# Layer-0 aggregation: a quarter of the odd groups' one-hot encoding moved from the Scalar engine to the Vector engine, with block addresses computed one group ahead

A Trainium2 kernel in raw Bass, reviewed for correctness before it was run.

## The reference

~~~python
import numpy as np
import jax
import jax.numpy as jnp
def _softmax(x, axis=-1):
    return jax.nn.softmax(x, axis=axis)
def _gelu(x):
    return jax.nn.gelu(x, approximate=True)
def _silu(x):
    return jax.nn.silu(x)
def _sigmoid(x):
    return jax.nn.sigmoid(x)
def _layernorm(x, axis=-1, eps=1e-05):
    m = jnp.mean(x, axis=axis, keepdims=True)
    v = jnp.var(x, axis=axis, keepdims=True)
    return (x - m) / jnp.sqrt(v + eps)
def _scatter_add(tgt, idx, src, axis=0):
    return tgt.at[idx].add(src)
def _segment_sum(src, seg, n):
    return jax.ops.segment_sum(src, seg, n)
kernel_name = 'mk_gnn_resnorm_d2_gnn_r8_3cdf98'
def setup_inputs(seed: int=0):
    np.random.seed(seed)
    _w = jnp.asarray
    def _rec_inputs():
        import jax
        import jax.numpy as jnp
        _gk = jax.random.key(seed)
        x = -0.0003713 + 1 * jax.random.normal(jax.random.fold_in(_gk, 1), (12500, 256), jnp.float32)
        src = jax.random.randint(jax.random.fold_in(_gk, 2), (200000,), 0, 12500, jnp.int32)
        dst = jax.random.randint(jax.random.fold_in(_gk, 3), (200000,), 0, 12500, jnp.int32)
        _o = jnp.argsort(dst, stable=True)
        src = src[_o]
        dst = dst[_o]
        edge_type_64 = jax.random.randint(jax.random.fold_in(_gk, 12), (200000,), 0, 64, jnp.int32)
        return (x, src, dst, edge_type_64)
    x, src, dst, edge_type_64 = _rec_inputs()
    def _L0_gnn_setup():
        import jax, jax.numpy as jnp
        import numpy as np
        N_NODES = 6250
        N_EDGES = 62500
        IN_DIM = 256
        HID = 64
        HEADS = 4
        N_REL = 64
        key = jax.random.key(seed)
        ks = jax.random.split(key, 16)
        s = 0.02
        return {'node_features': jax.random.normal(ks[0], (N_NODES, IN_DIM), jnp.float32), 'edge_index': jax.random.randint(ks[1], (2, N_EDGES), 0, N_NODES, jnp.int32), 'edge_relations': jax.random.randint(ks[2], (N_EDGES,), 0, N_REL, jnp.int32), 'query_emb': jax.random.normal(ks[3], (IN_DIM,), jnp.float32), 'Wq': jax.random.normal(ks[4], (IN_DIM, HID * HEADS), jnp.float32) * s, 'bq': jnp.zeros((HID * HEADS,), jnp.float32), 'Wk': jax.random.normal(ks[5], (IN_DIM, HID * HEADS), jnp.float32) * s, 'bk': jnp.zeros((HID * HEADS,), jnp.float32), 'Wv': jax.random.normal(ks[6], (IN_DIM, HID * HEADS), jnp.float32) * s, 'bv': jnp.zeros((HID * HEADS,), jnp.float32), 'rel_w': jax.random.normal(ks[7], (N_REL, HID), jnp.float32) * s, 'Wo': jax.random.normal(ks[8], (HID * HEADS, IN_DIM), jnp.float32) * s, 'bo': jnp.zeros((IN_DIM,), jnp.float32), 'gamma': jnp.ones((IN_DIM,), jnp.float32), 'beta': jnp.zeros((IN_DIM,), jnp.float32)}
    _L0_gnn_all = _L0_gnn_setup()
    _L0_gnn_in = {k: v for k, v in _L0_gnn_all.items() if k in ('query_emb', 'Wq', 'bq', 'Wk', 'bk', 'Wv', 'bv', 'rel_w', 'Wo', 'bo', 'gamma', 'beta')}
    del _L0_gnn_all
    def _L1_gnn_setup():
        import jax, jax.numpy as jnp
        import numpy as np
        N = 1250
        E = 40000
        D = 256
        key = jax.random.key(seed)
        ks = jax.random.split(key, 10)
        s = 1.0 / np.sqrt(D)
        return {'x0': jax.random.normal(ks[0], (N, D), jnp.float32), 'edge_index': jax.random.randint(ks[1], (2, E), 0, N, jnp.int32), 'W1': jax.random.normal(ks[2], (D, D), jnp.float32) * s, 'b1': jax.random.normal(ks[3], (D,), jnp.float32) * s, 'W2': jax.random.normal(ks[4], (D, D), jnp.float32) * s, 'b2': jax.random.normal(ks[5], (D,), jnp.float32) * s, 'wa1': jax.random.normal(ks[6], (D,), jnp.float32) * s, 'ba1': jax.random.normal(ks[7], (1,), jnp.float32) * s, 'wa2': jax.random.normal(ks[8], (D,), jnp.float32) * s, 'ba2': jax.random.normal(ks[9], (1,), jnp.float32) * s}
    _L1_gnn_all = _L1_gnn_setup()
    _L1_gnn_in = {k: v for k, v in _L1_gnn_all.items() if k in ('W1', 'b1', 'W2', 'b2', 'wa1', 'ba1', 'wa2', 'ba2')}
    del _L1_gnn_all
    return {'x': x, 'src': src, 'dst': dst, 'edge_type_64': edge_type_64, 'L0_gnn_query_emb': _L0_gnn_in['query_emb'], 'L0_gnn_Wq': _L0_gnn_in['Wq'], 'L0_gnn_bq': _L0_gnn_in['bq'], 'L0_gnn_Wk': _L0_gnn_in['Wk'], 'L0_gnn_bk': _L0_gnn_in['bk'], 'L0_gnn_Wv': _L0_gnn_in['Wv'], 'L0_gnn_bv': _L0_gnn_in['bv'], 'L0_gnn_rel_w': _L0_gnn_in['rel_w'], 'L0_gnn_Wo': _L0_gnn_in['Wo'], 'L0_gnn_bo': _L0_gnn_in['bo'], 'L0_gnn_gamma': _L0_gnn_in['gamma'], 'L0_gnn_beta': _L0_gnn_in['beta'], 'L1_gnn_W1': _L1_gnn_in['W1'], 'L1_gnn_b1': _L1_gnn_in['b1'], 'L1_gnn_W2': _L1_gnn_in['W2'], 'L1_gnn_b2': _L1_gnn_in['b2'], 'L1_gnn_wa1': _L1_gnn_in['wa1'], 'L1_gnn_ba1': _L1_gnn_in['ba1'], 'L1_gnn_wa2': _L1_gnn_in['wa2'], 'L1_gnn_ba2': _L1_gnn_in['ba2']}
def reference(x, src, dst, edge_type_64, L0_gnn_query_emb, L0_gnn_Wq, L0_gnn_bq, L0_gnn_Wk, L0_gnn_bk, L0_gnn_Wv, L0_gnn_bv, L0_gnn_rel_w, L0_gnn_Wo, L0_gnn_bo, L0_gnn_gamma, L0_gnn_beta, L1_gnn_W1, L1_gnn_b1, L1_gnn_W2, L1_gnn_b2, L1_gnn_wa1, L1_gnn_ba1, L1_gnn_wa2, L1_gnn_ba2):
    import jax
    import jax.numpy as jnp
    def _L0_gnn_ref(node_features, edge_index, edge_relations, query_emb, Wq, bq, Wk, bk, Wv, bv, rel_w, Wo, bo, gamma, beta):
        import jax, jax.numpy as jnp
        import numpy as np
        N_NODES = 6250
        N_EDGES = 62500
        IN_DIM = 256
        HID = 64
        HEADS = 4
        N_REL = 64
        N = node_features.shape[0]
        D = rel_w.shape[1]
        H = Wq.shape[1] // D
        enh = node_features + 0.1 * query_emb[None, :]
        Q = (enh @ Wq + bq).reshape(N, H, D)
        K = (enh @ Wk + bk).reshape(N, H, D)
        V = (enh @ Wv + bv).reshape(N, H, D)
        src, dst = (edge_index[0], edge_index[1])
        rel = rel_w[edge_relations]
        mod_k = K[src] + 0.2 * rel[:, None, :]
        scores = jnp.einsum('ehd,ehd->eh', Q[dst], mod_k) / D ** 0.5
        seg_max = jax.ops.segment_max(scores, dst, num_segments=N)
        ex = jnp.exp(scores - seg_max[dst])
        denom = jax.ops.segment_sum(ex, dst, num_segments=N)
        w = ex / denom[dst]
        agg = jax.ops.segment_sum(w[:, :, None] * V[src], dst, num_segments=N)
        deg = jax.ops.segment_sum(jnp.ones((src.shape[0],), jnp.float32), dst, num_segments=N)
        msgs = jnp.where(deg[:, None, None] > 0, agg, V)
        out = msgs.reshape(N, H * D) @ Wo + bo
        x = out + node_features
        mu = jnp.mean(x, axis=-1, keepdims=True)
        var = jnp.var(x, axis=-1, keepdims=True)
        return (x - mu) / jnp.sqrt(var + 1e-05) * gamma + beta
    def _L1_gnn_ref(x0, edge_index, W1, b1, W2, b2, wa1, ba1, wa2, ba2):
        import jax, jax.numpy as jnp
        import numpy as np
        N = 1250
        E = 40000
        D = 256
        n = x0.shape[0]
        leaky = lambda v: jax.nn.leaky_relu(v, 0.2)
        x0_i = leaky(x0 @ W1 + b1)
        x0_j = leaky(x0 @ W2 + b2)
        a1 = x0_i @ wa1 + ba1[0]
        a2 = x0_j @ wa2 + ba2[0]
        row, col = (edge_index[0], edge_index[1])
        att = jax.nn.sigmoid(a1[row] + a2[col])
        msg = att[:, None] * x0_j[col]
        out = jax.ops.segment_sum(msg, row, num_segments=n)
        return out + x0
    edge_index = jnp.stack([src, dst])
    x = _layernorm(x + _L0_gnn_ref(x, edge_index, edge_type_64, L0_gnn_query_emb, L0_gnn_Wq, L0_gnn_bq, L0_gnn_Wk, L0_gnn_bk, L0_gnn_Wv, L0_gnn_bv, L0_gnn_rel_w, L0_gnn_Wo, L0_gnn_bo, L0_gnn_gamma, L0_gnn_beta), axis=-1)
    x = _layernorm(x + _L1_gnn_ref(x, edge_index, L1_gnn_W1, L1_gnn_b1, L1_gnn_W2, L1_gnn_b2, L1_gnn_wa1, L1_gnn_ba1, L1_gnn_wa2, L1_gnn_ba2), axis=-1)
    return x
_drawn_inputs = setup_inputs
def setup_inputs(seed=0):
    import zlib
    import numpy as np
    out = dict(_drawn_inputs(seed))
    spreads = {'L0_gnn_bq': (0.0, 0.8),
     'L0_gnn_bk': (0.0, 2.0),
     'L0_gnn_bv': (0.0, 0.1),
     'L0_gnn_bo': (0.0, 0.1),
     'L0_gnn_gamma': (1.0, 0.2),
     'L0_gnn_beta': (0.0, 0.1)}
    factors = {'L0_gnn_query_emb': 5.262,
     'L0_gnn_Wq': 8.0,
     'L0_gnn_Wk': 8.0,
     'L0_gnn_Wv': 2.92,
     'L0_gnn_rel_w': 64.0,
     'L1_gnn_b1': 8.0}
    for name, (base, spread) in spreads.items():
        noise = np.random.default_rng([zlib.crc32(name.encode()), seed]).standard_normal(out[name].shape)
        drawn = base * np.exp(spread * noise) if base else spread * noise
        out[name] = jnp.asarray(drawn.astype(out[name].dtype))
    for name, factor in factors.items():
        out[name] = (out[name] * factor).astype(out[name].dtype)
    return out
~~~

## The kernel before

This version passed the check below.

Parts that the change does not touch are left out, as marked.

~~~python
import concourse.bass as bass
from concourse import mybir
from contextlib import ExitStack
fp32 = mybir.dt.float32
bf16 = mybir.dt.bfloat16
i32 = mybir.dt.int32
ALU = mybir.AluOpType
ACT = mybir.ActivationFunctionType
AX = mybir.AxisListType
P = 128
N = 12500
E = 200000
D = 256
H = 4
DH = D // H
R = 64
NB = -(-N // P)
LAST_ROWS = N - (NB - 1) * P
T = -(-E // P)
U = 4
V = 4
TURN = U * V
LAG = 2
RING = 32
LANDING = RING // U
TG = -(-T // U)
LEAD = 5
ATT_RING = 8
KV_RING = 5
SPREAD = 3
X_RING = 6
DEEP = 10
G = -(-(T + NB - 1) // TURN) * V
QUARTER = G // 4
S = G * U
BANKS = -(-S // 512)
C = S // P
AW = D + H
XW = D + 4
LOGN = 18
FREE = 11
F = (1 << LOGN) // P
NODE_BITS = 14
NODE_MASK = (1 << NODE_BITS) - 1
KEY_BIAS = 1 << 30
PAD_NODE = NB * P - 1
EPS = 1e-5
LOWEST = -1.0e30
# ... lines 49 to 59 left out
MERGES, MERGED_AT, MERGED_IN = plan_merges()
# ... lines 61 to 86 left out
def early(b, n=2):
    return isinstance(b, int) and b < n
def skewed(eng, stages, step=None):
    deepest = max(lag for lag, _ in stages)
    first = -(-(deepest + 4) // 4) * 4
# ... lines 92 to 107 left out
def rows_of(b):
    return LAST_ROWS if isinstance(b, int) and b == NB - 1 else P
def blocks_of(nc, eng, places, g):
    at = (g % QUARTER) * U
    return nc.values_load_multi_w_load_instructions(
# ... lines 113 to 119 left out
def gnn_kernel(nc, x, src, dst, edge_type, query, wq, bq, wk, bk, wv, bv, rel_w, wo, bo, gamma, beta,
               w1, b1, w2, b2, wa1, ba1, wa2, ba2, out):
    with ExitStack() as ctx:
        def sb(name, shape, dt=fp32):
            return ctx.enter_context(nc.sbuf_tensor(name, shape, dt))
        def dram(name, shape, dt=fp32):
            return nc.dram_tensor(name, shape, dt, kind="Internal").ap()
# ... lines 127 to 142 left out
        with ExitStack() as layer0:
            t["other0"] = layer0.enter_context(nc.sbuf_tensor("other0", [P, S], i32))
            t["places0"] = layer0.enter_context(nc.sbuf_tensor("places0", [P, S // 4], i32))
            t["score"] = layer0.enter_context(nc.sbuf_tensor("score", [P, S * H], fp32))
            t["keys"] = [layer0.enter_context(nc.sbuf_tensor(f"keys{u}", [P, F], i32)) for u in range(2)]
            t["two_signs"] = layer0.enter_context(nc.sbuf_tensor("two_signs", [P, 8], fp32))
# ... lines 149 to 160 left out
        with ExitStack() as middle:
            t["score"] = middle.enter_context(nc.sbuf_tensor("scratch", [P, 16 * D], fp32))
# ... lines 163 to 166 left out
def project(nc, t, query, wq, bq, wk, bk, wv, bv):
    x, tab, ident, ones = t["x"], t["node_tab"], t["ident"], t["ones"]
    with ExitStack() as ctx:
        def sb(name, shape, dt=fp32):
            return ctx.enter_context(nc.sbuf_tensor(name, shape, dt))
        def pb(name, shape):
            return [ctx.enter_context(nc.psum_tensor(f"{name}{u}", shape, fp32)) for u in range(2)]
        def sem(name):
            t["spent"].append(ctx.enter_context(nc.semaphore(name)))
# ... lines 176 to 283 left out
        def _(dve):
            pair = [keys[0][:, :].bitcast(fp32), keys[1][:, :].bitcast(fp32)]
            def sort():
# ... lines 287 to 302 left out
                for k in range(1, FREE + 1):
# ... lines 304 to 310 left out
                    dve.wait_ge(key_step, done)
                    dve.tensor_scalar(v, v, -1.0, None, ALU.mult).then_inc(key_step, 1)
                    done += 1
                    yield
                    if k == FREE:
                        dve.wait_ge(key_step, done)
                        dve.tensor_scalar(z, z, sign[:, 0:1], None, ALU.mult).then_inc(key_step, 1)
                        done += 1
                        yield
                    for j in range(k - 1, -1, -1):
# ... lines 321 to 323 left out
                        yield
                        dve.tensor_tensor(b[:, :, 1, :], a[:, :, 0, :], a[:, :, 1, :], ALU.max).then_inc(key_step, 1)
                        done += 1
                        now = 1 - now
# ... lines 328 to 348 left out
def build_steps(nc, t, layer):
    with ExitStack() as ctx:
        def sb(name, shape, dt=fp32):
            return ctx.enter_context(nc.sbuf_tensor(f"{name}_{layer}", shape, dt))
        def sem(name):
            t["spent"].append(ctx.enter_context(nc.semaphore(f"{name}_{layer}")))
# ... lines 355 to 370 left out
        ps_tile = ctx.enter_context(nc.psum_tensor(f"ps_tile_{layer}", [P, BANKS * 4, P], fp32))
        ps_val = [ctx.enter_context(nc.psum_tensor(f"ps_val{k}_{layer}", [P, 4, P], fp32)) for k in range(BANKS)]
# ... lines 373 to 516 left out
def edge_scores(nc, t, rel_w):
    with ExitStack() as ctx:
        def sb(name, shape, dt=fp32):
            return ctx.enter_context(nc.sbuf_tensor(name, shape, dt))
        def pb(name, shape, dt=fp32):
            return ctx.enter_context(nc.psum_tensor(name, shape, dt))
        def sem(name):
            t["spent"].append(ctx.enter_context(nc.semaphore(name)))
# ... lines 525 to 534 left out
        rows_in, rows_used = [nc.alloc_semaphore(name=f"s_rows_in{u}") for u in range(KV_RING)], sem("s_rows_used")
# ... lines 536 to 545 left out
        def _(sp):
            sp.dma_start(rel_in[:, :], rel_w).then_inc(weights_in, 16)
            def spread(g):
                if g >= SPREAD:
                    sp.wait_ge(hot_ready, g - SPREAD + 1)
                sp.dma_start(apart[g % SPREAD][:, :, :, :].rearrange("p n k e -> p n (k e)"),
                             t["what_rows"][:, g * U:(g + 1) * U, :].rearrange("n k e -> n (k e)").partition_broadcast(P))\
# ... lines 553 to 555 left out
            for g in range(G):
# ... lines 557 to 561 left out
                if g == MERGED_AT + 24:
                    sp.wait_ge(keys_out, 16)
                    sp.dma_start(t["local0"], t["local0_in"]).then_inc(local_in, 16)
                sp.wait_ge(rows_in[g % KV_RING], 16 * U * (g // KV_RING + 1))
                sp.dma_start(t["v_edges"][g * U * P:(g + 1) * U * P, :].rearrange("(k p) d -> p k d", p=P),
# ... lines 567 to 583 left out
        def _(act):
# ... lines 585 to 587 left out
            for g in range(G):
                act.wait_ge(spread_in[g % SPREAD], 16 * (g // SPREAD + 1))
                nc.scalar.activation(apart[g % SPREAD][:, :, :, :], apart[g % SPREAD][:, :, :, :], ACT.Abs,
                                     bias=minus_p[:, 0:1]).then_inc(apart_ready, 1)
                act.wait_ge(apart_ready, g + 1)
                if g >= 2:
                    act.wait_ge(picked, g - 1)
                nc.scalar.activation(hot[g % 2][:, :, :, :], apart[g % SPREAD][:, :, :, :], ACT.Relu,
                                     scale=-1.0, bias=t["ones"][:, 0:1]).then_inc(hot_ready, 1)
                for f, (at, _) in enumerate(MERGES):
                    q = g - at - 4
# ... lines 599 to 602 left out
        def _(dve):
            def halves(now, distance, first, end):
                return (z[:, first:end].rearrange("p (n two d) -> p n two d", two=2, d=distance) for z in (pair[now], pair[1 - now]))
            def merge():
                flips, done, now = 0, 0, MERGES[0][1]
                for k in range(FREE + 1, LOGN + 1):
                    for q in range(4):
                        v = pair[now][:, q * F // 4:(q + 1) * F // 4]
                        if done:
                            dve.wait_ge(exchanged, done)
                        dve.tensor_scalar(v, v, two_signs[:, k - FREE - 1:k - FREE], None, ALU.mult).then_inc(to_flip, 1)
                        yield
                    yield
                    yield
                    now = 0
                    for j in range(k - FREE - 1, -1, -1):
                        parts = 4 if j in (0, k - FREE - 1) else 1
                        for q in range(parts):
# ... lines 621 to 626 left out
                            if parts == 1:
                                yield
                            last = dve.tensor_tensor(b[:, :, 1, :], a[:, :, 0, :], a[:, :, 1, :], ALU.max)
                            if j == 0:
                                last.then_inc(to_flip, 1)
# ... lines 632 to 642 left out
                    for j in range(FREE - 1, -1, -1):
# ... lines 644 to 647 left out
                        yield
                        dve.tensor_tensor(b[:, :, 1, :], a[:, :, 0, :], a[:, :, 1, :], ALU.max).then_inc(exchanged, 1)
                        done += 1
                        now = 1 - now
# ... lines 652 to 673 left out
        def _(pe):
            pe.wait_ge(rel_ready, 1)
            for g in range(G):
                blocks = blocks_of(nc, pe, t["places0"], g)
                pe.wait_ge(hot_ready, g + 1)
                if g >= 2:
                    pe.wait_ge(picked_used, g - 1)
                for k in range(U):
                    nc.tensor.matmul(ps_rel[g % 2][:, k, :], hot[g % 2][0:R, 1, k, :], rel_02[:, :], start=True, stop=True)
                for k in range(U):
                    last = nc.tensor.matmul(ps_q[g % 2][:, k, :], hot[g % 2][:, 0, k, :],
                                            t["node_tab"][:, bass.ds(blocks[k] * AW, D)], start=True, stop=True)
                last.then_inc(picked, 1)
                for f, (at, source) in enumerate(MERGES):
                    q = g - at - 2
                    if 0 <= q < 4:
                        pe.wait_ge(to_flip, 4 * f + q + 1)
# ... lines 691 to 696 left out
def softmax_numerators(nc, t):
    with ExitStack() as ctx:
        def sb(name, shape, dt=fp32):
            return ctx.enter_context(nc.sbuf_tensor(name, shape, dt))
        def sem(name):
            t["spent"].append(ctx.enter_context(nc.semaphore(name)))
            return t["spent"][-1]
        W = S * H
        tab = t["node_tab"]
        y, fwd, bwd = tab[:, 0:W], tab[:, W:2 * W], tab[:, 2 * W:3 * W]
        loc, valid, pen = (tab[:, 3 * W + k * S:3 * W + (k + 1) * S] for k in range(3))
        score = t["score"]
        def by_edge(v):
# ... lines 710 to 721 left out
        ps_y = [ctx.enter_context(nc.psum_tensor(f"ps_y{u}", [P, H, P], fp32)) for u in range(2)]
        ps_rows = ctx.enter_context(nc.psum_tensor("ps_rows", [P, 4 * 512], fp32))
        ps_carry = ctx.enter_context(nc.psum_tensor("ps_carry", [P, 2, C, H], fp32))
# ... lines 725 to 733 left out
        def _(pe):
            ident = t["ident"]
            for c in range(C):
                last = nc.tensor.transpose(ps_rows[:, c * P:(c + 1) * P], t["local0"][:, c * P:(c + 1) * P], ident[:, :])
            last.then_inc(loc_turned, 1)
            for c in range(C):
# ... lines 740 to 774 left out
        def _(pool):
            for c in range(C):
                cols = slice(c * P * H, (c + 1) * P * H)
                pool.wait_ge(less_max, c + 1)
                if c == 0:
                    nc.gpsimd.memset(tab[:, 3 * W:], 0.0)
                nc.gpsimd.memset(fwd[:, cols], 0.0)
                nc.gpsimd.memset(bwd[:, cols], 0.0)
        @block.scalar
        def _(act):
# ... lines 785 to 787 left out
            nc.scalar.activation(by_head(restart[:, 0:W])[:, :, :, 1:P], differs[:, :, 1:P].unsqueeze(2).broadcast_to([P, C, H, P - 1]),
                                 ACT.Copy, scale=LOWEST).then_inc(restart_ready, 1)
            for k in range(2):
                act.wait_ge(nodes_turned, k + 1)
                nc.scalar.copy(rows[2 + k], ps_rows[0:H, 0:S]).then_inc(nodes_copied, 1)
            act.wait_ge(reach_ready, 1)
            nc.scalar.activation(cont_pen, cont[:, 0:S], ACT.Copy, scale=-LOWEST, bias=LOWEST).then_inc(pens_ready, 1)
            for k in range(2):
                act.wait_ge(reach_ready, 2 + k)
                nc.scalar.activation(reach[k], reach[k], ACT.Copy, scale=-LOWEST, bias=LOWEST).then_inc(pens_ready, 1)
            for k in range(2):
                act.wait_ge(ends_turned, k + 1)
# ... lines 800 to 806 left out
        def _(dve):
# ... lines 808 to 810 left out
            dve.tensor_tensor(differs[:, :, 1:P], other[:, :, 1:P], other[:, :, 0:P - 1], ALU.not_equal).then_inc(differs_ready, 1)
            step(dve.tensor_scalar(valid, loc, 0.0, None, ALU.is_ge))
            step(dve.scalar_tensor_tensor(valid, loc, float(P - 1), valid, ALU.is_le, ALU.mult))
            step(dve.tensor_scalar(pen, valid, 1.0, -LOWEST, ALU.subtract, ALU.mult))
# ... lines 815 to 820 left out
            for k, edge, none in ((2, P - 1, 2.0), (3, 0, 1.0)):
                shape = [P, C, H]
                at = by_edge(loc)[:, :, edge:edge + 1].broadcast_to(shape)
                step(dve.tensor_scalar(ends[:, k, :, :], at, none, None, ALU.add))
                step(dve.tensor_tensor(ends[:, k, :, :], ends[:, k, :, :], by_edge(valid)[:, :, edge:edge + 1].broadcast_to(shape), ALU.mult))
                step(dve.tensor_scalar(ends[:, k, :, :], ends[:, k, :, :], none, None, ALU.subtract))
            dve.sem_inc(nodes_ready, 1)
            dve.wait_ge(y_copied, C)
            dve.wait_ge(restart_ready, 1)
            dve.memset(cont[:, 0:1], 0.0)
            dve.memset(cont[:, S:S + 1], 0.0)
            step(dve.tensor_tensor_scan(fwd, restart[:, 0:W], y, LOWEST, ALU.add, ALU.max))
            step(dve.tensor_copy(ends[:, 0, :, :], by_head(fwd)[:, :, :, P - 1]))
            dve.wait_ge(nodes_copied, 2)
            leave_end, leave_start, last_node, first_node = rows
            step(dve.tensor_tensor(cont[:, 1:S], first_node[:, 1:S], last_node[:, 0:S - 1], ALU.is_equal))
            step(dve.tensor_tensor(first_node[:, :], first_node[:, :], last_node[:, :], ALU.is_equal))
            dve.sem_inc(reach_ready, 1)
            step(dve.tensor_tensor(reach[0], first_node, cont[:, 0:S], ALU.mult))
            dve.sem_inc(reach_ready, 1)
            dve.tensor_tensor(reach[1], first_node, cont[:, 1:S + 1], ALU.mult).then_inc(reach_ready, 1)
            step(dve.tensor_tensor_scan(bwd[:, ::-1], restart[:, W:0:-1], y[:, ::-1], LOWEST, ALU.add, ALU.max))
            step(dve.tensor_copy(ends[:, 1, :, :], by_head(bwd)[:, :, :, 0]))
            dve.sem_inc(ends_ready, 1)
            dve.wait_ge(pens_ready, 3)
            dve.memset(carry[0][:, 0:1], LOWEST)
            step(dve.memset(carry[1][:, S - 1:S], LOWEST))
            dve.wait_ge(ends_copied, 1)
            step(dve.tensor_tensor_scan(leave_end[:, :], reach[0], leave_end[:, :], LOWEST, ALU.add, ALU.max))
            step(dve.tensor_tensor(carry[0][:, 1:S], leave_end[:, 0:S - 1], cont_pen[:, 1:S], ALU.add))
            dve.wait_ge(ends_copied, 2)
            step(dve.tensor_tensor_scan(leave_start[:, ::-1], reach[1][:, ::-1], leave_start[:, ::-1], LOWEST, ALU.add, ALU.max))
            step(dve.tensor_tensor(carry[1][:, 0:S - 1], leave_start[:, 1:S], cont_pen[:, 1:S], ALU.add))
            dve.sem_inc(carry_ready, 1)
            dve.wait_ge(carry_turned, 1)
            for k, edge in ((0, 0), (1, P - 1)):
                step(dve.tensor_copy(ends[:, k, :, :], by_head(y)[:, :, :, edge]))
                step(dve.tensor_tensor(by_head(y)[:, :, :, edge], by_head(y)[:, :, :, edge], ps_carry[:, k, :, :], ALU.max))
            step(dve.tensor_tensor_scan(fwd, restart[:, 0:W], y, LOWEST, ALU.add, ALU.max))
            step(dve.tensor_tensor_scan(bwd[:, ::-1], restart[:, W:0:-1], y[:, ::-1], LOWEST, ALU.add, ALU.max))
            for k, edge in ((0, 0), (1, P - 1)):
                step(dve.tensor_copy(by_head(y)[:, :, :, edge], ends[:, k, :, :]))
            for c in range(C + 1):
                if c < C:
                    cols = slice(c * P * H, (c + 1) * P * H)
                    dve.tensor_tensor(fwd[:, cols], fwd[:, cols], bwd[:, cols], ALU.max).then_inc(maxed, 1)
                if c:
                    cols = slice((c - 1) * P * H, c * P * H)
                    dve.wait_ge(maxed, c)
                    dve.tensor_tensor(y[:, cols], y[:, cols], fwd[:, cols], ALU.subtract).then_inc(less_max, 1)
            for c in range(C):
                dve.wait_ge(w_turned, c + 1)
                dve.memset(y[:, c * P * H:(c + 1) * P * H], 0.0).then_inc(emptied, 1)
            dve.wait_ge(emptied, C)
def aggregate(nc, t):
    with ExitStack() as ctx:
        def sb(name, shape, dt=fp32):
            return ctx.enter_context(nc.sbuf_tensor(name, shape, dt))
        def sem(name):
            return ctx.enter_context(nc.semaphore(name))
        tab = t["node_tab"]
        hot = [sb(f"a_hot{u}", [P, U, P]) for u in range(4)]
        far = [sb(f"a_far{u}", [P, U, P], bf16) for u in range(3)]
        terms = [sb(f"a_terms{u}", [P, U, AW]) for u in range(DEEP)]
        ps_sum = [ctx.enter_context(nc.psum_tensor(f"ps_sum{u}", [P, U, 512], fp32)) for u in range(2)]
        rows_in, weights_put, weighed = [sem(f"a_rows_in{u}") for u in range(DEEP)], sem("a_weights_put"), sem("a_weighed")
        far_ready, hot_ready, summed, added = sem("a_far_ready"), sem("a_hot_ready"), sem("a_summed"), sem("a_added")
        block = ctx.enter_context(nc.Block())
        @block.sync
        def _(sp):
            for g in range(G):
                if g >= DEEP:
                    sp.wait_ge(summed, g - DEEP + 1)
                sp.dma_start(terms[g % DEEP][:, :, 0:D],
                             t["v_edges"][g * U * P:(g + 1) * U * P, :].rearrange("(k p) d -> p k d", p=P)).then_inc(rows_in[g % DEEP], 16)
        @block.gpsimd
        def _(pool):
            for spent in t["spent"]:
                pool.sem_clear(spent)
            for g in range(G):
                pool.wait_ge(rows_in[g % DEEP], 16 * (g // DEEP + 1))
                weight = t["score"][:, g * U * H:(g + 1) * U * H].rearrange("p (k h) -> p k h", h=H)
                by_head = terms[g % DEEP][:, :, 0:D].rearrange("p k (h d) -> p k h d", h=H)
                nc.gpsimd.tensor_tensor(by_head, by_head, weight.unsqueeze(3).broadcast_to([P, U, H, DH]), ALU.mult).then_inc(weighed, 1)
        @block.scalar
        def _(act):
            def measure(g):
                if g >= 3:
                    act.wait_ge(hot_ready, g - 2)
                for k in range(U):
                    at = g * U + k
                    last = nc.scalar.activation(far[g % 3][:, k, :], t["iota"][:, :], ACT.Abs, scale=-1.0, bias=t["local0"][:, at:at + 1])
                last.then_inc(far_ready, 1)
            def put_weights(g):
                if g >= DEEP:
                    act.wait_ge(summed, g - DEEP + 1)
                nc.scalar.copy(terms[g % DEEP][:, :, D:AW],
                               t["score"][:, g * U * H:(g + 1) * U * H].rearrange("p (k h) -> p k h", h=H)).then_inc(weights_put, 1)
            def encode(g):
                if g >= 4:
                    act.wait_ge(summed, g - 3)
                act.wait_ge(far_ready, g + 1)
                nc.scalar.activation(hot[g % 4][:, :, :], far[g % 3][:, :, :], ACT.Relu, scale=-1.0, bias=t["ones"][:, 0:1]).then_inc(hot_ready, 1)
            measure(0)
            for g in range(G):
                if g + 1 < G:
                    measure(g + 1)
                encode(g)
                put_weights(g)
        @block.vector
        def _(dve):
            for g in range(G):
                blocks = blocks_of(nc, dve, t["places0"], g)
                dve.wait_ge(summed, g + 1)
                for k in range(U):
                    acc = tab[:, bass.ds(blocks[k] * AW, AW)]
                    if g * U + k:
                        dve.wait_ge(added, g * U + k)
                    dve.tensor_tensor(acc, acc, ps_sum[g % 2][:, k, 0:AW], ALU.add).then_inc(added, 1)
            dve.wait_ge(added, G * U)
        @block.tensor
        def _(pe):
            for g in range(G):
                pe.wait_ge(hot_ready, g + 1)
                pe.wait_ge(weights_put, g + 1)
                pe.wait_ge(weighed, g + 1)
                if g >= 2:
                    pe.wait_ge(added, (g - 1) * U)
                for k in range(U):
                    last = nc.tensor.matmul(ps_sum[g % 2][:, k, 0:AW], hot[g % 4][:, k, :], terms[g % DEEP][:, k, :],
                                            start=True, stop=True)
                last.then_inc(summed, 1)
def update_nodes(nc, t, wo, bo, gamma, beta, w1, b1, w2, b2, wa1, ba1, wa2, ba2):
    with ExitStack() as ctx:
        def sb(name, shape, dt=fp32):
            return ctx.enter_context(nc.sbuf_tensor(name, shape, dt))
        def ring(name, shape, n=4):
            return [sb(f"{name}{u}", shape) for u in range(n)]
        def pb(name, shape):
            return [ctx.enter_context(nc.psum_tensor(f"{name}{u}", shape, fp32)) for u in range(2)]
        def sem(name):
            return ctx.enter_context(nc.semaphore(name))
        tab, ident, ones_h = t["node_tab"], t["ident"], t["ones_h"]
        slots = tab[:, 0:NB * AW].rearrange("p (b w) -> p b w", w=AW)
        w_o, w_12 = sb("w_o", [P, 2, D]), sb("w_12", [P, 2, 2 * D])
        wide = {n: sb(f"wide_{n}", [P, D]) for n in ("gamma", "beta", "wa1", "wa2")}
        ba = sb("ba", [P, 2])
        b_row, b_rest = (sb(f"n_b_row{k}", [3 * D // P, P])[:, :] for k in range(2))
        b_part = [sb(f"n_b_part{k}", [3 * D // P, P], bf16)[:, :] for k in range(3)]
        b_parts = sb("b_parts6", [3, 3 * D], bf16)
        over, alone = sb("n_over", [P, NB, H]), sb("n_alone", [P, NB])
        x_in, v_in = ring("n_x", [P, D], X_RING), ring("n_v", [P, D])
        msg, y, z, x1 = ([t["score"][:, (4 * k + u) * D:(4 * k + u + 1) * D] for u in range(4)] for k in range(4))
        msg_t, x1_t = ring("n_msg_t", [P, 2, P]), ring("n_x1_t", [P, 2, P])
        hx, small = ring("n_hx", [P, D + XW]), ring("n_small", [P, 24], 8)
        eps = sb("n_eps", [P, 1])
        ps_msg, ps_x1, ps_o, ps_h = pb("ps_msg", [P, 2, P]), pb("ps_x1", [P, 2, P]), pb("ps_o", [P, D]), pb("ps_h", [P, 2 * D])
        biases_in, w_o_in = sem("n_biases_in"), sem("n_w_o_in")
        weights_in, pads_set, b_parts_in, pool_step = sem("n_weights_in"), sem("xj_pads_set"), nc.alloc_semaphore(name="n_b_parts_in"), sem("pool_step6")
        v_loaded, x_loaded = [sem(f"n_v_loaded{u}") for u in range(4)], [sem(f"n_x_loaded{u}") for u in range(X_RING)]
        xj_stored = [sem(f"xj_stored{u}") for u in range(4)]
        over_ready, divided, msg_ready, y_ready, y_stats = (sem(f"n_{n}") for n in ("over_ready", "divided", "msg_ready", "y_ready", "y_stats"))
        y_var, y_over, y_normed, z_stats, z_var = (sem(f"n_{n}") for n in ("y_var", "y_over", "y_normed", "z_stats", "z_var"))
        z_over, x1_ready, a1_ready, xj_ready = (sem(f"n_{n}") for n in ("z_over", "x1_ready", "a1_ready", "xj_ready"))
        msg_t_ready, y_std, z_std, doubled, x1_t_ready, leaked = (sem(f"n_{n}") for n in ("msg_t_ready", "y_std", "z_std", "doubled", "x1_t_ready", "leaked"))
        fifth_ready, y_shift, z_shift = sem("n_fifth_ready"), sem("n_y_shift"), sem("n_z_shift")
        msg_turned, o_ready, x1_turned, h_ready = (sem(f"n_{n}") for n in ("msg_turned", "o_ready", "x1_turned", "h_ready"))
        z_scaled, z_moved, z_ready = sem("n_z_scaled"), sem("n_z_moved"), sem("n_z_ready")
        block = ctx.enter_context(nc.Block())
        def live(b):
            return 0 <= b < NB
        @block.sync
        def _(sp):
            for k, b in enumerate((bo, b1, b2)):
                sp.dma_start(b_row[2 * k:2 * k + 2, :], b.rearrange("(a n) -> a n", n=P)).then_inc(biases_in, 16)
            sp.dma_start(w_o[:, :, :], wo.rearrange("(c p) n -> p c n", p=P)).then_inc(w_o_in, 16)
# ... lines 997 to 1009 left out
            for n, a in (("gamma", gamma), ("beta", beta), ("wa1", wa1), ("wa2", wa2)):
                sp.dma_start(wide[n][:, :], a.partition_broadcast(P)).then_inc(weights_in, 16)
            for k, (w, a) in enumerate(((w1, ba1), (w2, ba2))):
                sp.dma_start(w_12[:, :, k * D:(k + 1) * D], w.rearrange("(c p) n -> p c n", p=P)).then_inc(weights_in, 16)
                sp.dma_start(ba[:, k:k + 1], a.partition_broadcast(P)).then_inc(weights_in, 16)
            for i in range(1, NB + 12):
                if live(i - 12):
# ... lines 1017 to 1019 left out
                    sp.dma_start(t["xj_rows"][b * P:b * P + r, :], hx[b % 4][0:r, D:D + XW]).then_inc(xj_stored[b % 4], 16)
                if live(i) and i >= 3:
                    load_v(i)
                    load_x(i)
# ... lines 1024 to 1046 left out
        def _(act):
            act.wait_ge(pads_set, 5)
            def fifth(b):
                act.wait_ge(h_ready, b + 1)
                if b >= 4:
                    act.wait_ge(xj_ready, b - 3)
                    act.wait_ge(xj_stored[b % 4], 16 * (b // 4))
                nc.scalar.activation(hx[b % 4][:, 0:2 * D], ps_h[b % 2][:, :], ACT.Copy, scale=0.2).then_inc(fifth_ready, 1)
            def copy_x1_t(b):
                act.wait_ge(x1_turned, b + 1)
# ... lines 1057 to 1059 left out
            def root_z(b):
                act.wait_ge(z_var, b + 1)
                nc.scalar.activation(small[b % 8][:, 18:19], small[b % 8][:, 15:16], ACT.Sqrt, bias=eps[:, 0:1]).then_inc(z_std, 1)
            def double(b):
                act.wait_ge(x1_ready, b + 1)
                nc.scalar.activation(tab[:, b * AW:b * AW + D], x1[b % 4], ACT.Copy, scale=2.0).then_inc(doubled, 1)
            def root_y(b):
                act.wait_ge(y_var, b + 1)
                nc.scalar.activation(small[b % 8][:, 16:17], small[b % 8][:, 13:14], ACT.Sqrt, bias=eps[:, 0:1]).then_inc(y_std, 1)
            def copy_msg_t(b):
                act.wait_ge(msg_turned, b + 1)
# ... lines 1071 to 1073 left out
            def normalise_z(b):
                act.wait_ge(z_shift, b + 1)
                if b >= 4:
                    act.wait_ge(x1_turned, b - 3)
                    act.wait_ge(doubled, b - 3)
                nc.scalar.activation(x1[b % 4], z[b % 4], ACT.Identity, scale=small[b % 8][:, 19:20], bias=small[b % 8][:, 21:22])\
                    .then_inc(x1_ready, 1)
            def normalise_y(b):
                act.wait_ge(y_shift, b + 1)
                nc.scalar.activation(y[b % 4], y[b % 4], ACT.Identity, scale=small[b % 8][:, 17:18], bias=small[b % 8][:, 20:21])\
                    .then_inc(y_normed, 1)
            for i in range(NB + 9):
# ... lines 1086 to 1129 left out
        def _(dve):
            den = slots[:, :, D:AW]
            dve.tensor_scalar(alone[:, :].unsqueeze(2), den[:, :, 0:1], 0.0, None, ALU.is_equal).then_inc(over_ready, 1)
            dve.tensor_scalar(over[:, :, :], den, 0.5, None, ALU.max).then_inc(over_ready, 1)
            dve.wait_ge(over_ready, 2)
            dve.reciprocal(over[:, :, :], over[:, :, :]).then_inc(over_ready, 1)
            dve.wait_ge(over_ready, 3)
            dve.wait_ge(pads_set, 5)
            def leak(b):
                dve.wait_ge(fifth_ready, b + 1)
                dve.tensor_tensor(hx[b % 4][:, 0:2 * D], ps_h[b % 2][:, :], hx[b % 4][:, 0:2 * D], ALU.max).then_inc(leaked, 1)
            def row_sum1(b):
                dve.wait_ge(leaked, b + 1)
# ... lines 1143 to 1156 left out
            def divide(b):
                if b >= 4:
                    dve.wait_ge(msg_turned, b - 3)
                dve.tensor_tensor(msg[b % 4].rearrange("p (h d) -> p h d", h=H), tab[:, b * AW:b * AW + D].rearrange("p (h d) -> p h d", h=H),
                                  over[:, b, :].unsqueeze(2).broadcast_to([P, H, DH]), ALU.mult).then_inc(divided, 1)
            def invert_z(b):
# ... lines 1163 to 1201 left out
def attend(nc, t):
    with ExitStack() as ctx:
        def sb(name, shape, dt=fp32):
            return ctx.enter_context(nc.sbuf_tensor(name, shape, dt))
        def sem(name):
            return ctx.enter_context(nc.semaphore(name))
        tab = t["node_tab"]
        rows = sb("t_rows", [P, RING * XW])
        slots, needs = sb("t_slots", [P, S // 4], i32), sb("t_needs", [P, S // 16], i32)
# ... lines 1211 to 1213 left out
        ps_sum = [ctx.enter_context(nc.psum_tensor(f"ps_xsum{u}", [P, U, D], fp32)) for u in range(4)]
        ps_a1 = ps_sum[3][0:NB, 0, 0:P]
        ps_ends = ps_sum[2][0:1, 0:2, :].rearrange("p k e -> p (k e)")[:, 0:C * P // U]
        ps_steps = [ps_sum[u][:, :, :].rearrange("p k (two e) -> p (k two) e", e=P) for u in range(2)]
        halves = ((0, 8), (8, C))
        rows_in, a1_in = [sem(f"t_rows_in{u}") for u in range(LANDING)], [sem(f"t_a1_in{u}") for u in range(ATT_RING)]
        a1_turned, a1_staged, a1_spread, a1_copied, a1_stored = (sem(f"t_a1_{n}") for n in ("turned", "staged", "spread", "copied", "stored"))
        att_ready, hot_att_ready, summed, added = sem("att_ready"), sem("hot_att_ready"), sem("t_summed"), sem("t_added")
        landed, freed, table_step = sem("t_landed"), sem("t_freed"), sem("t_table_step")
        slots_set, needs_set, ends_spread, ends_summed, ends_set = (sem(f"t_{n}") for n in ("slots_set", "needs_set", "ends_spread", "ends_summed", "ends_set"))
        block = ctx.enter_context(nc.Block())
        @block.sync
        def _(sp):
            for n, (lo, hi) in enumerate(halves):
                sp.wait_ge(a1_copied, n + 1)
                sp.dma_start(t["a1_rows"][lo * P:hi * P, :].rearrange("(c p) e -> p c e", p=P), a1_steps[:, lo:hi, :]).then_inc(a1_stored, 16)
            sp.wait_ge(a1_stored, 2 * 16)
            sp.wait_ge(ends_set, 1)
            for j in range(TG):
                sp.wait_ge(rows_in[j % LANDING], 16 * U * (j // LANDING + 1))
                sp.sem_inc(landed, 1)
                if 0 <= j - 4 < TG - LANDING:
                    end = sp.value_load(ends[0:1, j - 4:j - 3], min_val=U, max_val=S)
                    sp.wait_ge(summed, end)
                    sp.sem_inc(freed, 1)
        @block.gpsimd
# ... lines 1240 to 1249 left out
        def _(act):
# ... lines 1251 to 1255 left out
            def load_a1(g):
                if g >= ATT_RING:
                    act.wait_ge(summed, (g - ATT_RING + 1) * U)
                act.dma_start(att[g % ATT_RING][:, :, :].rearrange("p k e -> p (k e)"),
                              t["a1_rows"][g * U:(g + 1) * U, :].rearrange("k e -> (k e)").partition_broadcast(P)).then_inc(a1_in[g % ATT_RING], 16)
# ... lines 1261 to 1278 left out
        def _(dve):
# ... lines 1280 to 1282 left out
            dve.tensor_scalar(needs[:, :], needs[:, :], TG - 1, 1, ALU.min, ALU.add).then_inc(needs_set, 1)
            dve.tensor_scalar(slots[:, :], slots[:, :], RING - 1, None, ALU.bitwise_and).then_inc(slots_set, 1)
            step(dve.tensor_tensor(ends_at[:, :], t["tile_end1"][:, :, 1], t["tile_base"][:, :], ALU.add))
            dve.tensor_tensor(ends_diag[:, :, :], t["ident"][:, U - 1::U].unsqueeze(1).broadcast_to([P, C, P // U]),
# ... lines 1287 to 1295 left out
            def add(g, k, block):
                acc = tab[:, bass.ds(block * AW, D)]
                dve.wait_ge(summed, g * U + k - k % 2 + 2)
                if g * U + k:
                    dve.wait_ge(added, g * U + k)
                dve.tensor_tensor(acc, acc, ps_sum[g % 4][:, k, :], ALU.add).then_inc(added, 1)
            for g in range(G + 3):
                if g >= 3:
# ... lines 1304 to 1311 left out
        def _(pe):
# ... lines 1313 to 1318 left out
            pe.wait_ge(ends_spread, 1)
            nc.tensor.matmul(ps_ends, t["ones"][:, 0:1], ends_diag[:, :, :], start=True, stop=True).then_inc(ends_summed, 1)
            pe.wait_ge(a1_copied, 2)
            pe.wait_ge(ends_set, 1)
            pe.wait_ge(slots_set, 1)
            for g in range(G):
                slot = slots_of(nc, pe, slots, g)
                for k in range(U):
# ... lines 1327 to 1329 left out
                    nc.tensor.matmul(ps_sum[g % 4][:, k, :], att[g % ATT_RING][:, k, :], rows[:, bass.ds(slot[k] * XW, D)], start=True, stop=True)\
                        .then_inc(summed, 1)
def finish(nc, t):
    with ExitStack() as ctx:
        def sem(name):
            return ctx.enter_context(nc.semaphore(name))
        tab = t["node_tab"]
        y = [ctx.enter_context(nc.sbuf_tensor(f"f_y{u}", [P, D], fp32)) for u in range(8)]
        small = [ctx.enter_context(nc.sbuf_tensor(f"f_small{u}", [P, 16], fp32)) for u in range(8)]
        eps, eps_set = ctx.enter_context(nc.sbuf_tensor("f_eps", [P, 1], fp32)), sem("f_eps_set")
# ... lines 1340 to 1353 left out
        def _(act):
            act.wait_ge(eps_set, 1)
            def root(b):
                act.wait_ge(var_ready, b + 1)
                nc.scalar.activation(small[b % 8][:, 8:9], small[b % 8][:, 7:8], ACT.Sqrt, bias=eps[:, 0:1]).then_inc(std_ready, 1)
            def store(b):
                if b % 2:
# ... lines 1361 to 1370 left out
        def _(dve):
            dve.memset(eps[:, :], EPS).then_inc(eps_set, 1)
            def measure(b):
                dve.bn_stats(small[b % 8][:, 0:6], tab[:, b * AW:b * AW + D]).then_inc(spread, 1)
            def invert(b):
                dve.wait_ge(std_ready, b + 1)
# ... lines 1377 to 1391 left out
_INS = ["x", "src", "dst", "edge_type_64", "L0_gnn_query_emb", "L0_gnn_Wq", "L0_gnn_bq", "L0_gnn_Wk", "L0_gnn_bk",
        "L0_gnn_Wv", "L0_gnn_bv", "L0_gnn_rel_w", "L0_gnn_Wo", "L0_gnn_bo", "L0_gnn_gamma", "L0_gnn_beta",
        "L1_gnn_W1", "L1_gnn_b1", "L1_gnn_W2", "L1_gnn_b2", "L1_gnn_wa1", "L1_gnn_ba1", "L1_gnn_wa2", "L1_gnn_ba2"]
def kernel(**inputs):
# ... lines 1396 to 1400 left out
    for name in _INS:
        a = _np.ascontiguousarray(inputs[name])
        arrays[f"in_{name}"] = a
        args.append(nc.dram_tensor(f"in_{name}", a.shape, mybir.dt.from_np(a.dtype), kind="ExternalInput").ap())
    out = nc.dram_tensor("out", (N, D), fp32, kind="ExternalOutput").ap()
# ... lines 1406 to 1409 left out
~~~

## The change

In the aggregate phase the Scalar engine builds every one-hot tile through an Abs pass and a Relu pass. The change takes the last tile of each odd group away from it and lets the Vector engine build that tile with one `is_equal` against an iota copy, which sits in unused columns of a PSUM bank. It also loads the next group's block numbers and lowers the accumulator addresses in the middle of the current group, so that register work no longer stands between a group's arrival and its first add.

~~~diff
--- before.py
+++ after.py
@@ -884,8 +884,12 @@
         terms = [sb(f"a_terms{u}", [P, U, AW]) for u in range(DEEP)]
         ps_sum = [ctx.enter_context(nc.psum_tensor(f"ps_sum{u}", [P, U, 512], fp32)) for u in range(2)]
         rows_in, weights_put, weighed = [sem(f"a_rows_in{u}") for u in range(DEEP)], sem("a_weights_put"), sem("a_weighed")
         far_ready, hot_ready, summed, added = sem("a_far_ready"), sem("a_hot_ready"), sem("a_summed"), sem("a_added")
+        iota_put, last_hot = sem("a_iota_put"), sem("a_last_hot")
+        ps_iota = ps_sum[1][:, U - 1, 512 - P:512]
+        def by_act(g):
+            return U - g % 2
         block = ctx.enter_context(nc.Block())
         @block.sync
         def _(sp):
             for g in range(G):
@@ -906,9 +910,9 @@
         def _(act):
             def measure(g):
                 if g >= 3:
                     act.wait_ge(hot_ready, g - 2)
-                for k in range(U):
+                for k in range(by_act(g)):
                     at = g * U + k
                     last = nc.scalar.activation(far[g % 3][:, k, :], t["iota"][:, :], ACT.Abs, scale=-1.0, bias=t["local0"][:, at:at + 1])
                 last.then_inc(far_ready, 1)
             def put_weights(g):
@@ -919,30 +923,51 @@
             def encode(g):
                 if g >= 4:
                     act.wait_ge(summed, g - 3)
                 act.wait_ge(far_ready, g + 1)
-                nc.scalar.activation(hot[g % 4][:, :, :], far[g % 3][:, :, :], ACT.Relu, scale=-1.0, bias=t["ones"][:, 0:1]).then_inc(hot_ready, 1)
+                nc.scalar.activation(hot[g % 4][:, 0:by_act(g), :], far[g % 3][:, 0:by_act(g), :], ACT.Relu, scale=-1.0, bias=t["ones"][:, 0:1]).then_inc(hot_ready, 1)
             measure(0)
             for g in range(G):
                 if g + 1 < G:
                     measure(g + 1)
                 encode(g)
                 put_weights(g)
         @block.vector
         def _(dve):
+            def sums_of(g):
+                sums = [tab[:, bass.ds(block * AW, AW)] for block in blocks_of(nc, dve, t["places0"], g)]
+                for acc in sums:
+                    dve.lower_ap(acc)
+                return sums
+            def encode_last(g):
+                at = g * U + U - 1
+                if g >= 4:
+                    dve.wait_ge(summed, g - 3)
+                dve.tensor_scalar(hot[g % 4][:, U - 1, :], ps_iota, t["local0"][:, at:at + 1], None, ALU.is_equal).then_inc(last_hot, 1)
+            dve.tensor_copy(ps_iota, t["iota"][:, :]).then_inc(iota_put, 1)
+            dve.wait_ge(iota_put, 1)
+            encode_last(1)
+            encode_last(3)
+            sums = sums_of(0)
             for g in range(G):
-                blocks = blocks_of(nc, dve, t["places0"], g)
-                dve.wait_ge(summed, g + 1)
-                for k in range(U):
-                    acc = tab[:, bass.ds(blocks[k] * AW, AW)]
+                for k, acc in enumerate(sums):
                     if g * U + k:
                         dve.wait_ge(added, g * U + k)
+                    if k == 0:
+                        dve.wait_ge(summed, g + 1)
                     dve.tensor_tensor(acc, acc, ps_sum[g % 2][:, k, 0:AW], ALU.add).then_inc(added, 1)
+                    if k == 0 and g % 2 and g + 4 < G:
+                        encode_last(g + 4)
+                    if k == 1 and g + 1 < G:
+                        following = sums_of(g + 1)
+                sums = following
             dve.wait_ge(added, G * U)
         @block.tensor
         def _(pe):
             for g in range(G):
                 pe.wait_ge(hot_ready, g + 1)
+                if g % 2:
+                    pe.wait_ge(last_hot, max(g // 2 + 1, 2))
                 pe.wait_ge(weights_put, g + 1)
                 pe.wait_ge(weighed, g + 1)
                 if g >= 2:
                     pe.wait_ge(added, (g - 1) * U)
~~~

## The check

The check is the build for the chip, then a run in the instruction-level simulator with its race detector on. The run must end, and the outputs must be finite and agree with the reference within bounds. The ways it can end:

A. it passes
B. a data race: two accesses to the same memory (SBUF, PSUM or DRAM) that nothing orders, a PSUM bank conflict among them
C. a semaphore race: a wait that different increments can meet, or an increment or clear that is not ordered with a wait and can change what the wait sees
D. deadlock or hang: instructions wait on each other for ever, whether the build finds the cycle, the simulator stops, or the run times out
E. NaN or inf turns up in an output or on the way
F. wrong values: finite, but they differ from the reference by more than the check allows
G. a read of memory that was never written or still holds another tile's data, or an access out of bounds
H. the build refuses the kernel: no space, an operand or instruction that the hardware rules do not allow, or a check of the builder such as low-precision accumulation
I. the chip stops the program with an error

## The review, before the run

Numbers used: G = 416, U = 4, AW = 260. `ps_sum` is two tensors of four banks each, so it fills all eight PSUM banks. `ps_iota` is columns 384 to 511 of the last bank of `ps_sum[1]`.

**PSUM bank shared by iota and sums (least trust).**
- Odd groups write columns 0 to 259 of that bank at k = 3, so the columns are disjoint from `ps_iota`.
- Each matmul has `start=True`. The Trainium skill's PSUM page says this clears the written bits over the bank and leaves the data of columns it does not write. The iota therefore survives 208 such matmuls.
- The unchanged `ps_q` and `ps_rel` code already depends on neighbouring data surviving a later start.

**Bank conflict between Tensor and Vector.**
- Start: the copy and `encode_last(1)`, `encode_last(3)` all touch the bank before group 1. The Tensor engine waits on `max(g // 2 + 1, 2)`, which is 2 for g = 1, so both reads are complete. Without the `max`, the read for group 3 could meet group 1's write.
- Steady state: `encode_last(g + 4)` is issued after add k = 0 of odd g, which follows `dve.wait_ge(summed, g + 1)`. Group g's matmuls are then done.
- The next writer of the bank is group g + 2, which waits for `added >= (g + 1) * U`. That value comes from add k = 3 of group g, later in the same in-order Vector queue than the encode.
- The earlier phases already count on Vector completion order, for example two `carry` memsets with one `step`.
- Group g + 1 uses the other four banks.

**Hot ring.**
- Odd groups use only `hot[1]` and `hot[3]`. The Scalar engine writes slots 0 to 2 and the Vector engine slot 3, so they never overlap.
- Reuse: `encode_last(g + 4)` needs group g's matmuls finished, and `summed >= g + 1` gives that. The Scalar wait `summed >= g - 3` is unchanged.
- Reads: the Tensor engine waits on `hot_ready` and, for odd g, on `last_hot`. Encodes run in the order 1, 3, 5, …, 415. Group g needs count g // 2 + 1: group 5 needs 3, group 415 needs 208. The guard `g + 4 < G` lets g = 411 issue the 208th.

**Far ring.** `measure` and `encode` both use `by_act(g)`, 4 or 3, so no stale or unwritten slot is read. The wait on `hot_ready` still fits a ring of three.

**Same-engine order.** The iota copy is followed by `dve.wait_ge(iota_put, 1)` before it is read. The chain of `added` waits is intact; swapping it with the `summed` wait changes nothing.

**Deadlock.** Group g needs `encode_last(g)` from Vector trip g - 4, adds of trip g - 2, and Scalar encode g, which needs sums of g - 4. Every dependency points backwards. The first two encodes wait on no sum.

**Semaphores.**
- `iota_put` and `last_hot` each have a single incrementing engine.
- The Pool engine clears `t["spent"]` in this phase. The phase's own semaphores must be distinct from the spent ones. The old version needed that for 16, the new one for 18. The allocator is not shown, so a small doubt remains.

**Addresses and registers.**
- `sums_of(g + 1)` runs at k = 1 while accumulators 2 and 3 of the current group are pending, so roughly twice as many register values are live.
- `lower_ap` only asks for the address arithmetic earlier; the add still names the same access pattern.
- `following` is always bound before `sums = following`; the last trip reuses a stale list harmlessly.
- A builder refusal over `lower_ap` or registers is the other remaining doubt.

**Operands and numerics.**
- `tensor_scalar` takes one PSUM input and a `[P, 1]` SBUF scalar and writes fp32 to SBUF. The copy into PSUM is fp32.
- `local0` holds integers, so `is_equal` gives exactly what Relu(1 - |d|) gives, including 0 for positions outside the tile.
- `local0` and `iota` are ready before this block, as the Scalar engine reads them with no wait.

Chances: A 87%, B 4%, C 2%, D 1%, E 1%, F 1%, G 1%, H 3%, I 0%.

Forecast: A

## The result

The version passed the check. It also gave the right result on a Trainium2 chip.

## An earlier try

An earlier version of this change failed with a data race:

~~~text
PsumBankConflict: PSUM bank conflict (core 0): PE WRITE(ps_sum1) and the earlier DVE READ(ps_sum1) both use PSUM bank 7, partitions 0-31, and nothing orders them: the earlier instruction is DVE instruction #2024 and engine PE is only synchronized with DVE instructions through #2023. Two engines may not access one 2048-byte PSUM bank within the same 32-partition quadrant at the same time, reads included and whether or not their bytes overlap (here partitions 0-127 on DVE and 0-127 on PE): the bank is one single-ported RAM per partition and the hardware does not arbitrate. On trn2 the NEFF runs to completion and NRT reports TRAINIUM_NC_ERROR_TYPE_PSUM_COLLISION (NRT_EXEC_COMPLETED_WITH_ERR, code 1004), a colliding read can return corrupted data and a colliding Activation or DVE write is mostly dropped; measured for every pairing of a PE write, an Activation read or write and a DVE read or write in one block, clean across quadrants and across banks. Order the two with a semaphore wait, or put them on different banks. (neuron-cc's scheduler fences such pairs, in a pass concourse does not run; Tile serializes the accesses to each PSUM bank.)
[cut]
~~~

From that version to this one:

~~~diff
--- before.py
+++ after.py
@@ -960,19 +960,19 @@
                     if k == 1 and g + 1 < G:
                         following = sums_of(g + 1)
                 sums = following
             dve.wait_ge(added, G * U)
         @block.tensor
         def _(pe):
             for g in range(G):
                 pe.wait_ge(hot_ready, g + 1)
                 if g % 2:
-                    pe.wait_ge(last_hot, g // 2 + 1)
+                    pe.wait_ge(last_hot, max(g // 2 + 1, 2))
                 pe.wait_ge(weights_put, g + 1)
                 pe.wait_ge(weighed, g + 1)
                 if g >= 2:
                     pe.wait_ge(added, (g - 1) * U)
                 for k in range(U):
                     last = nc.tensor.matmul(ps_sum[g % 2][:, k, 0:AW], hot[g % 4][:, k, :], terms[g % DEEP][:, k, :],
                                             start=True, stop=True)
                 last.then_inc(summed, 1)
 def update_nodes(nc, t, wo, bo, gamma, beta, w1, b1, w2, b2, wa1, ba1, wa2, ba2):
~~~

## Which parts matter

Each of these was run through the same check:

- the change without its part at lines 923 to 923 (from `nc.scalar.activation(hot[g % 4][:, :, :], far[g % 3][:, :, :], ACT.Rel`) of the kernel before: failed with a data race ("RaceCondition: Single-core race (core 0) / WRITE(a_hot1) without proper synchronization with prior op WRITE(a_hot1) which is DVE instruction #2023, but this WRITE is only synchronized with DVE instructions through #2021. / Prior Instruction I-40498 : DVE TensorScalarPtr wait:S[a_iota_put]>=1 out=[dt.float32@a_hot1_set+384:[[512, 128], [1, 128]]] in=[dt.float32@ps_sum1_set+1920:[[2048, 128], [1, 128]], dt.float32@keys0_set+7:[[2048, 128], [1, 1]]] op0=AluOpType.is_equal reverse0=False op1=AluOpType.bypass reverse1=False apply_transpose=False is_tensor_sca")
- the change without its part at lines 932 to 940 (from `for g in range(G):`) of the kernel before: deadlocked ("DeadlockException: Deadlock detected! / simulate(): machine quiescent with 17 timeline(s) still parked — deadlock: /   core 0 I-34826: parked on SemWait { wait: SyncWait { sync_type: semaphore, id: 207, ant_name: Some("a_summed"), wait_mode: sem_ge_imm, wait_value: Some(2), wait_reg: None }, receive_overhead_ns: 0 }")

## Why

**The shared bank at the start.** `ps_iota` is columns 384 to 511 of the fourth bank of `ps_sum[1]`. Odd groups' matmuls for k = 3 write columns 0 to 259 of that bank. Disjoint columns do not help, because the rule is per bank and 32-partition quadrant.

The Vector engine issues the iota copy, `encode_last(1)` and `encode_last(3)` before its loop. The Tensor engine first writes the bank in group 1, behind `pe.wait_ge(last_hot, max(g // 2 + 1, 2))`. At g = 1 this asks for 2, so both reads are done.

The earlier try asked for `g // 2 + 1`, which is 1 at g = 1. That covers the iota copy and `encode_last(1)`, but not `encode_last(3)`. It failed with "the earlier instruction is DVE instruction #2024 and engine PE is only synchronized with DVE instructions through #2023". The race report of the run with the full-width Relu, whose Vector code is the same, names #2023 as the `is_equal` that reads `keys0_set+7`. Column 7 is 1 * 4 + 3, so that is `encode_last(1)`, and #2024, the next instruction, is `encode_last(3)`. From g = 3 on, `g // 2 + 1` is at least 2, so the `max` acts only in group 1.

**The shared bank in steady state.**
- `encode_last(g + 4)` stands after the k = 0 add of odd g. That add follows `dve.wait_ge(summed, g + 1)`, so group g's writes are over.
- The next writer is group g + 2. It waits for `added` to reach (g + 1) * U, which only the k = 3 add of group g supplies. That add stands later in the same queue.
- Had the encode been placed after the k = 3 add, the `added` wait would no longer cover its read. The `last_hot` wait of group g + 2 counts only up to the encode for g + 2. This placement was not run.

**The iota under `start=True`.** The Trainium skill's PSUM page says such a matmul clears the written bits of the bank and leaves bytes it does not write. The iota is written once and read 208 times, so the right result depends on this.

**The split one-hot tile.** On odd groups `by_act(g)` is 3, in `measure` and in the Relu alike, and the Vector engine owns slot 3. With the Relu left at full width the run failed with a race on `a_hot1` against #2023. The unordered write is the Scalar engine's for group 1, since its next write to that buffer, in group 5, waits for `summed` to reach 2. The full-width Relu would also have read a slot of `far[1]` that nothing in this phase had written at group 1. The race was reported first, so that consequence was not observed.

**Counts of `last_hot`.** Two encodes precede the loop, and odd g from 1 to 411 add 206 more, 208 in all. Group 415 asks for 208.

Without the new Vector body nothing raises `last_hot`. In the Tensor code the wait on it stands before group 1's matmuls, and only those raise `summed` to 2. The Vector engine, after group 0's adds, waits for that 2. The run deadlocked with a wait on `a_summed` for 2. The Scalar engine's `encode(5)` and the sync engine's load for g = 11 wait for the same value, so the printed line does not say which engine it is.

**Not settled.** No run removes only the `added` wait, the early address lowering or the `iota_put` wait. The pass shows that the build accepts `lower_ap` and the longer-lived registers. It does not show how much room is left.

## On a chip

The version gave the right result on a Trainium2 chip, which agrees with the skill's PSUM page that a starting matmul leaves bytes it does not write, here the iota columns. No figure shown says whether the phase became faster.

## The review in hindsight

The forecast was right. The deciding step was the work on the shared bank: the review put it first, computed the wait at g = 1 as 2, and wrote "Without the `max`, the read for group 3 could meet group 1's write." The earlier try failed in just that way. The split of the hot ring and the count of 208 also hold: the run with the full-width Relu fits the split, and the pass fits the count.

One support was weaker than it read. For data that survives a later start the review cited "The unchanged `ps_q` and `ps_rel` code", but the declarations of those tensors are left out. The printed `attend` code shows the pattern directly: `ps_xsum` is `[P, U, D]`, so two 256-column sums share a bank, and each is written with `start=True`.

## What to carry to other kernels

When a constant is parked in unused columns of a PSUM bank, every access to it has to be ordered against every matmul write to that bank in the same 32-partition quadrants, because disjoint columns do not prevent a conflict. Check the prologue separately: a count that is right for the data a group consumes can be one short of covering a look-ahead read issued before the loop. In steady state, find the increment the next writer waits for, and confirm that it is attached to an engine instruction that is the read itself or stands after it in the reader's queue, or that it stands, on whichever engine, behind a wait that covers the read, or behind an explicit drain of the reader's engine. When a tile is split between two engines, narrow every pass that writes it.
